# Reworked start-up: bias and selector preparation moved to the Pool engine, loads reissued from the sync queue, and an early square-root activation

A Trainium2 kernel in raw Bass, reviewed for correctness before it was run.

## The reference

~~~python
import numpy as np
import jax
import jax.numpy as jnp
def _softmax(x, axis=-1):
    return jax.nn.softmax(x, axis=axis)
def _gelu(x):
    return jax.nn.gelu(x, approximate=True)
def _silu(x):
    return jax.nn.silu(x)
def _sigmoid(x):
    return jax.nn.sigmoid(x)
def _layernorm(x, axis=-1, eps=1e-05):
    m = jnp.mean(x, axis=axis, keepdims=True)
    v = jnp.var(x, axis=axis, keepdims=True)
    return (x - m) / jnp.sqrt(v + eps)
def _scatter_add(tgt, idx, src, axis=0):
    return tgt.at[idx].add(src)
def _segment_sum(src, seg, n):
    return jax.ops.segment_sum(src, seg, n)
kernel_name = 'mk_gnn_preln_d4_gnn_r32_1defdc'
def setup_inputs(seed: int=0):
    np.random.seed(seed)
    _w = jnp.asarray
    def _rec_inputs():
        import jax
        import jax.numpy as jnp
        _gk = jax.random.key(seed)
        x = -0.0005963 + 1.001 * jax.random.normal(jax.random.fold_in(_gk, 1), (96, 1024), jnp.float32)
        _s = jax.random.randint(jax.random.fold_in(_gk, 2), (768,), 0, 96, jnp.int32)
        _d = jax.random.randint(jax.random.fold_in(_gk, 3), (768,), 0, 96, jnp.int32)
        _loop = jnp.arange(96, dtype=jnp.int32)
        src = jnp.concatenate([_s, _d, _loop])
        dst = jnp.concatenate([_d, _s, _loop])
        _o = jnp.argsort(dst, stable=True)
        src = src[_o]
        dst = dst[_o]
        edge_type_5 = jax.random.randint(jax.random.fold_in(_gk, 13), (1632,), 0, 5, jnp.int32)
        return (x, src, dst, edge_type_5)
    x, src, dst, edge_type_5 = _rec_inputs()
    def _L0_gnn_setup():
        import jax, jax.numpy as jnp
        import numpy as np
        N = 96
        E = 3072
        IN_F = 1024
        OUT_F = 1024
        H = 16
        D = OUT_F // H
        NUM_ETYPES = 4
        def _build_mask(edge_index, edge_type, edge_type_weights, dtype):
            src, dst = (edge_index[0], edge_index[1])
            w = jax.nn.softplus(edge_type_weights)
            mask = jnp.full((N, N), -jnp.inf, dtype=dtype)
            mask = mask.at[src, dst].set(w[edge_type - 1])
            diag = jnp.diagonal(mask)
            idx = jnp.arange(N)
            mask = mask.at[idx, idx].set(jnp.where(jnp.isneginf(diag), w[3], diag))
            return mask
        key = jax.random.key(seed)
        ks = jax.random.split(key, 20)
        p = lambda k, shape: jax.random.normal(k, shape, dtype=jnp.float32) * 0.02
        return {'x': jax.random.normal(ks[0], (N, IN_F), dtype=jnp.float32), 'edge_index': jax.random.randint(ks[1], (2, E), 0, N), 'edge_type': jax.random.randint(ks[2], (E,), 1, NUM_ETYPES + 1), 'edge_type_weights': jnp.ones((NUM_ETYPES,), jnp.float32) + 0.1 * jax.random.normal(ks[3], (NUM_ETYPES,), dtype=jnp.float32), 'wq': p(ks[4], (OUT_F, IN_F)), 'bq': p(ks[5], (OUT_F,)), 'wk': p(ks[6], (OUT_F, IN_F)), 'bk': p(ks[7], (OUT_F,)), 'wv': p(ks[8], (OUT_F, IN_F)), 'bv': p(ks[9], (OUT_F,)), 'wiq': p(ks[10], (OUT_F, OUT_F)), 'biq': p(ks[11], (OUT_F,)), 'wik': p(ks[12], (OUT_F, OUT_F)), 'bik': p(ks[13], (OUT_F,)), 'wiv': p(ks[14], (OUT_F, OUT_F)), 'biv': p(ks[15], (OUT_F,)), 'wo': p(ks[16], (OUT_F, OUT_F)), 'bo': p(ks[17], (OUT_F,))}
    _L0_gnn_all = _L0_gnn_setup()
    _L0_gnn_in = {k: v for k, v in _L0_gnn_all.items() if k in ('edge_type_weights', 'wq', 'bq', 'wk', 'bk', 'wv', 'bv', 'wiq', 'biq', 'wik', 'bik', 'wiv', 'biv', 'wo', 'bo')}
    del _L0_gnn_all
    def _L1_gnn_setup():
        import jax, jax.numpy as jnp
        import numpy as np
        N_NODES = 25000
        N_EDGES = 12500
        D = 1024
        def _sage_layer(h, edge_src, edge_dst, deg_inv, W_self, W_neigh, b):
            msg = h[edge_src]
            agg = jax.ops.segment_sum(msg, edge_dst, num_segments=h.shape[0])
            mean = agg * deg_inv[:, None]
            return h @ W_self + mean @ W_neigh + b
        key = jax.random.key(seed)
        ks = jax.random.split(key, 8)
        s = 1.0 / np.sqrt(D)
        return {'x': jax.random.normal(ks[0], (N_NODES, D), dtype=jnp.float32), 'edge_src': jax.random.randint(ks[1], (N_EDGES,), 0, N_NODES, dtype=jnp.int32), 'edge_dst': jax.random.randint(ks[2], (N_EDGES,), 0, N_NODES, dtype=jnp.int32), 'W_self0': jax.random.normal(ks[3], (D, D), dtype=jnp.float32) * s, 'W_neigh0': jax.random.normal(ks[4], (D, D), dtype=jnp.float32) * s, 'b0': jnp.zeros((D,), dtype=jnp.float32), 'W_self1': jax.random.normal(ks[5], (D, D), dtype=jnp.float32) * s, 'W_neigh1': jax.random.normal(ks[6], (D, D), dtype=jnp.float32) * s, 'b1': jnp.zeros((D,), dtype=jnp.float32)}
    _L1_gnn_all = _L1_gnn_setup()
    _L1_gnn_in = {k: v for k, v in _L1_gnn_all.items() if k in ('W_self0', 'W_neigh0', 'b0', 'W_self1', 'W_neigh1', 'b1')}
    del _L1_gnn_all
    def _L2_gnn_setup():
        import jax, jax.numpy as jnp
        import numpy as np
        N = 625
        E = 10000
        D_IN = 1024
        D_OUT = 1024
        key = jax.random.key(seed)
        k1, k2, k3, k4 = jax.random.split(key, 4)
        x = jax.random.normal(k1, (N, D_IN), dtype=jnp.float32)
        edge_index = jax.random.randint(k2, (2, E), 0, N, dtype=jnp.int64)
        W = jax.random.normal(k3, (D_OUT, D_IN), dtype=jnp.float32) * (1.0 / np.sqrt(D_IN))
        b = jax.random.normal(k4, (D_OUT,), dtype=jnp.float32) * 0.01
        return {'x': x, 'edge_index': edge_index, 'W': W, 'b': b}
    _L2_gnn_all = _L2_gnn_setup()
    _L2_gnn_in = {k: v for k, v in _L2_gnn_all.items() if k in ('W', 'b')}
    del _L2_gnn_all
    def _L3_gnn_setup():
        import jax, jax.numpy as jnp
        import numpy as np
        N_NODES = 50000
        N_EDGES = 50000
        IN_DIM = 1024
        MID_DIM = 256
        def _gcn_conv(x, W, b, src, dst, norm, n):
            xw = x @ W
            msg = xw[src] * norm[:, None]
            out = jax.ops.segment_sum(msg, dst, num_segments=n)
            return out + b
        key = jax.random.key(seed)
        k1, k2, k3, k4 = jax.random.split(key, 4)
        x = jax.random.normal(k1, (N_NODES, IN_DIM), dtype=jnp.float32)
        edge_index = jax.random.randint(k2, (2, N_EDGES), 0, N_NODES, dtype=jnp.int64)
        W1 = jax.random.normal(k3, (IN_DIM, MID_DIM), dtype=jnp.float32) * (2.0 / (IN_DIM + MID_DIM)) ** 0.5
        W2 = jax.random.normal(k4, (MID_DIM, IN_DIM), dtype=jnp.float32) * (2.0 / (MID_DIM + IN_DIM)) ** 0.5
        b1 = jnp.zeros((MID_DIM,), dtype=jnp.float32)
        b2 = jnp.zeros((IN_DIM,), dtype=jnp.float32)
        return {'x': x, 'edge_index': edge_index, 'W1': W1, 'b1': b1, 'W2': W2, 'b2': b2}
    _L3_gnn_all = _L3_gnn_setup()
    _L3_gnn_in = {k: v for k, v in _L3_gnn_all.items() if k in ('W1', 'b1', 'W2', 'b2')}
    del _L3_gnn_all
    return {'x': x, 'src': src, 'dst': dst, 'edge_type_5': edge_type_5, 'L0_gnn_edge_type_weights': _L0_gnn_in['edge_type_weights'], 'L0_gnn_wq': _L0_gnn_in['wq'], 'L0_gnn_bq': _L0_gnn_in['bq'], 'L0_gnn_wk': _L0_gnn_in['wk'], 'L0_gnn_bk': _L0_gnn_in['bk'], 'L0_gnn_wv': _L0_gnn_in['wv'], 'L0_gnn_bv': _L0_gnn_in['bv'], 'L0_gnn_wiq': _L0_gnn_in['wiq'], 'L0_gnn_biq': _L0_gnn_in['biq'], 'L0_gnn_wik': _L0_gnn_in['wik'], 'L0_gnn_bik': _L0_gnn_in['bik'], 'L0_gnn_wiv': _L0_gnn_in['wiv'], 'L0_gnn_biv': _L0_gnn_in['biv'], 'L0_gnn_wo': _L0_gnn_in['wo'], 'L0_gnn_bo': _L0_gnn_in['bo'], 'L1_gnn_W_self0': _L1_gnn_in['W_self0'], 'L1_gnn_W_neigh0': _L1_gnn_in['W_neigh0'], 'L1_gnn_b0': _L1_gnn_in['b0'], 'L1_gnn_W_self1': _L1_gnn_in['W_self1'], 'L1_gnn_W_neigh1': _L1_gnn_in['W_neigh1'], 'L1_gnn_b1': _L1_gnn_in['b1'], 'L2_gnn_W': _L2_gnn_in['W'], 'L2_gnn_b': _L2_gnn_in['b'], 'L3_gnn_W1': _L3_gnn_in['W1'], 'L3_gnn_b1': _L3_gnn_in['b1'], 'L3_gnn_W2': _L3_gnn_in['W2'], 'L3_gnn_b2': _L3_gnn_in['b2']}
def reference(x, src, dst, edge_type_5, L0_gnn_edge_type_weights, L0_gnn_wq, L0_gnn_bq, L0_gnn_wk, L0_gnn_bk, L0_gnn_wv, L0_gnn_bv, L0_gnn_wiq, L0_gnn_biq, L0_gnn_wik, L0_gnn_bik, L0_gnn_wiv, L0_gnn_biv, L0_gnn_wo, L0_gnn_bo, L1_gnn_W_self0, L1_gnn_W_neigh0, L1_gnn_b0, L1_gnn_W_self1, L1_gnn_W_neigh1, L1_gnn_b1, L2_gnn_W, L2_gnn_b, L3_gnn_W1, L3_gnn_b1, L3_gnn_W2, L3_gnn_b2):
    import jax
    import jax.numpy as jnp
    def _L0_gnn_ref(x, edge_index, edge_type, edge_type_weights, wq, bq, wk, bk, wv, bv, wiq, biq, wik, bik, wiv, biv, wo, bo):
        import jax, jax.numpy as jnp
        import numpy as np
        N = 96
        E = 3072
        IN_F = 1024
        OUT_F = 1024
        H = 16
        D = OUT_F // H
        NUM_ETYPES = 4
        def _build_mask(edge_index, edge_type, edge_type_weights, dtype):
            src, dst = (edge_index[0], edge_index[1])
            w = jax.nn.softplus(edge_type_weights)
            mask = jnp.full((N, N), -jnp.inf, dtype=dtype)
            mask = mask.at[src, dst].set(w[edge_type - 1])
            diag = jnp.diagonal(mask)
            idx = jnp.arange(N)
            mask = mask.at[idx, idx].set(jnp.where(jnp.isneginf(diag), w[3], diag))
            return mask
        q = x @ wq.T + bq
        k = x @ wk.T + bk
        v = x @ wv.T + bv
        q2 = (q @ wiq.T + biq).reshape(N, H, D).transpose(1, 0, 2)
        k2 = (k @ wik.T + bik).reshape(N, H, D).transpose(1, 0, 2)
        v2 = (v @ wiv.T + biv).reshape(N, H, D).transpose(1, 0, 2)
        mask = _build_mask(edge_index, edge_type, edge_type_weights, x.dtype)
        scale = 1.0 / np.sqrt(D).astype(np.float32)
        scores = jnp.einsum('hnd,hmd->hnm', q2, k2) * scale + mask[None]
        attn = jax.nn.softmax(scores, axis=-1)
        out = jnp.einsum('hnm,hmd->hnd', attn, v2)
        out = out.transpose(1, 0, 2).reshape(N, OUT_F)
        return out @ wo.T + bo
    def _L1_gnn_ref(x, edge_src, edge_dst, W_self0, W_neigh0, b0, W_self1, W_neigh1, b1):
        import jax, jax.numpy as jnp
        import numpy as np
        N_NODES = 25000
        N_EDGES = 12500
        D = 1024
        def _sage_layer(h, edge_src, edge_dst, deg_inv, W_self, W_neigh, b):
            msg = h[edge_src]
            agg = jax.ops.segment_sum(msg, edge_dst, num_segments=h.shape[0])
            mean = agg * deg_inv[:, None]
            return h @ W_self + mean @ W_neigh + b
        N = x.shape[0]
        deg = jax.ops.segment_sum(jnp.ones_like(edge_dst, dtype=x.dtype), edge_dst, num_segments=N)
        deg_inv = 1.0 / jnp.maximum(deg, 1.0)
        h = jax.nn.relu(_sage_layer(x, edge_src, edge_dst, deg_inv, W_self0, W_neigh0, b0))
        out = _sage_layer(h, edge_src, edge_dst, deg_inv, W_self1, W_neigh1, b1)
        return out
    def _L2_gnn_ref(x, edge_index, W, b):
        import jax, jax.numpy as jnp
        import numpy as np
        N = 625
        E = 10000
        D_IN = 1024
        D_OUT = 1024
        num_nodes = x.shape[0]
        self_idx = jnp.arange(num_nodes, dtype=edge_index.dtype)
        ei = jnp.concatenate([edge_index, jnp.stack([self_idx, self_idx], axis=0)], axis=1)
        row, col = (ei[0], ei[1])
        h = jnp.einsum('nd,od->no', x, W) + b
        deg = jnp.zeros((num_nodes,), dtype=h.dtype).at[row].add(1.0)
        deg_inv_sqrt = deg ** (-0.5)
        norm = deg_inv_sqrt[row] * deg_inv_sqrt[col]
        msg = norm[:, None] * h[col]
        out = jax.ops.segment_sum(msg, row, num_segments=num_nodes)
        return out
    def _L3_gnn_ref(x, edge_index, W1, b1, W2, b2):
        import jax, jax.numpy as jnp
        import numpy as np
        N_NODES = 50000
        N_EDGES = 50000
        IN_DIM = 1024
        MID_DIM = 256
        def _gcn_conv(x, W, b, src, dst, norm, n):
            xw = x @ W
            msg = xw[src] * norm[:, None]
            out = jax.ops.segment_sum(msg, dst, num_segments=n)
            return out + b
        n = x.shape[0]
        loops = jnp.arange(n, dtype=edge_index.dtype)
        src = jnp.concatenate([edge_index[0], loops])
        dst = jnp.concatenate([edge_index[1], loops])
        deg = jax.ops.segment_sum(jnp.ones_like(dst, dtype=x.dtype), dst, num_segments=n)
        dis = jnp.where(deg > 0, jax.lax.rsqrt(jnp.maximum(deg, 1.0)), 0.0)
        norm = dis[src] * dis[dst]
        h = jax.nn.relu(_gcn_conv(x, W1, b1, src, dst, norm, n))
        out = _gcn_conv(h, W2, b2, src, dst, norm, n)
        return out
    edge_index = jnp.stack([src, dst])
    h = jnp.maximum(_layernorm(x, axis=-1), 0.0)
    x = x + _L0_gnn_ref(h, edge_index, edge_type_5, L0_gnn_edge_type_weights, L0_gnn_wq, L0_gnn_bq, L0_gnn_wk, L0_gnn_bk, L0_gnn_wv, L0_gnn_bv, L0_gnn_wiq, L0_gnn_biq, L0_gnn_wik, L0_gnn_bik, L0_gnn_wiv, L0_gnn_biv, L0_gnn_wo, L0_gnn_bo)
    h = jnp.maximum(_layernorm(x, axis=-1), 0.0)
    x = x + _L1_gnn_ref(h, src, dst, L1_gnn_W_self0, L1_gnn_W_neigh0, L1_gnn_b0, L1_gnn_W_self1, L1_gnn_W_neigh1, L1_gnn_b1)
    h = jnp.maximum(_layernorm(x, axis=-1), 0.0)
    x = x + _L2_gnn_ref(h, edge_index, L2_gnn_W, L2_gnn_b)
    h = jnp.maximum(_layernorm(x, axis=-1), 0.0)
    x = x + _L3_gnn_ref(h, edge_index, L3_gnn_W1, L3_gnn_b1, L3_gnn_W2, L3_gnn_b2)
    return x
_drawn_inputs = setup_inputs
def setup_inputs(seed=0):
    import zlib
    import numpy as np
    out = dict(_drawn_inputs(seed))
    spreads = {'L1_gnn_b0': (0.0, 0.1),
     'L1_gnn_b1': (0.0, 0.1),
     'L3_gnn_b1': (0.0, 0.1),
     'L3_gnn_b2': (0.0, 0.1)}
    factors = {'L0_gnn_edge_type_weights': 64.0,
     'L0_gnn_wq': 8.0,
     'L0_gnn_bq': 8.0,
     'L0_gnn_wk': 8.0,
     'L0_gnn_bk': 64.0,
     'L0_gnn_bv': 7.5,
     'L0_gnn_wiq': 8.0,
     'L0_gnn_biq': 64.0,
     'L0_gnn_wik': 8.0,
     'L0_gnn_bik': 64.0,
     'L0_gnn_biv': 4.726,
     'L0_gnn_bo': 2.949,
     'L2_gnn_b': 8.0}
    for name, (base, spread) in spreads.items():
        noise = np.random.default_rng([zlib.crc32(name.encode()), seed]).standard_normal(out[name].shape)
        drawn = base * np.exp(spread * noise) if base else spread * noise
        out[name] = jnp.asarray(drawn.astype(out[name].dtype))
    for name, factor in factors.items():
        out[name] = (out[name] * factor).astype(out[name].dtype)
    return out
~~~

## The kernel before

This version passed the check below.

Parts that the change does not touch are left out, as marked.

~~~python
import concourse.bass as bass
from concourse import mybir
from contextlib import ExitStack
N, D, F = 96, 1024, 256
P = 128
KC = D // P
H, DH = 16, 64
NE, EC = 1632, 17
HB = D // 2
HC = KC // 2
TW = HC * N
SR, BR = 44, 76
LN_EPS = 1e-5
SCALE = 1.0 / DH ** 0.5
NO_EDGE = -1.0e30
TRI = 32768.0
UNITS, UNIT = 50, 2 * D
RAW, RING = 5, 10
Q, K, V, Q2, K2, V2, O, SAGE0, SAGE1, GCN2, GCN3A, GCN3B = range(12)
FIRST_UNIT = {Q: 0, K: 4, V: 8, Q2: 12, K2: 16, V2: 20, O: 24, SAGE0: 28, SAGE1: 36, GCN2: 44, GCN3A: 48, GCN3B: 49}
CHUNKS = 2 * UNITS
BY_DVE = 1
BEFORE = {i: 2 * u for i, u in FIRST_UNIT.items()}
EVENTS = [("h0T", 2), ("eqA", 2), ("eqB", 2), ("qT", 2), ("voids", 1), ("kT", 2), ("keyA", 2), ("keyB", 2),
# ... lines 25 to 35 left out
FILL = bank_fills()
# ... lines 37 to 39 left out
WARM = {"h0T": 18, "h1T": 14, "hiddenT": 2, "h2T": 14, "h3T": 14}
PIECES = [(0, 5), (5, 9), (9, 13), (13, 17)]
ACT_HI = ["h0T", "qT", "kT", "vT", "headsT", "h1T", "mean1T", "hiddenT", "mean2T", "h2T", "h3T", "gT"]
HI_COUNT = {}
for _name in ACT_HI:
    for _j in range(1 if _name == "gT" else 2):
        HI_COUNT[_name, _j] = len(HI_COUNT) + 1
def gnn_kernel(nc, x_in, weights, biases, edges, edge_w, out):
    f32, f32r, bf16, i32 = mybir.dt.float32, mybir.dt.float32r, mybir.dt.bfloat16, mybir.dt.int32
    ALU, ACT, AX = mybir.AluOpType, mybir.ActivationFunctionType, mybir.AxisListType
    ctx = ExitStack()
    with ctx:
        def sb(name, shape, dt=f32):
            return ctx.enter_context(nc.sbuf_tensor(name, shape, dt))
        def sem(name):
            return ctx.enter_context(nc.semaphore(name))
        raw = sb("raw", [P, RAW, 2, D])
        w_hi = sb("w_hi", [P, RING, D], f32r)
        w_lo = sb("w_lo", [P, RING, D], f32r)
        x = sb("x", [N, D])
        h = sb("h", [N, D])
        ev = sb("ev", [N, 2, D])
        a_hi = sb("a_hi", [P, 3, KC, N], f32r)
        a_lo = sb("a_lo", [P, 3, KC, N], f32r)
        q2T = sb("q2T", [P, KC, N])
        k2T = sb("k2T", [P, KC, N])
        S = sb("S", [N, EC, N])
        PT = sb("PT", [N, EC, N])
        onehot = PT[:, :, :].rearrange("p c n -> p (c n)").bitcast(bf16).rearrange("p (k c n) -> p k c n", k=2, c=EC)
        oh_src, oh_dst = onehot[:, 0], onehot[:, 1]
        diag = S
        oh_key = sb("oh_key", [N, EC, N], bf16)
        same = oh_key
        b_parts = sb("b_parts", [BR, D], f32r)
        b_raw = ev[0:BR, 1, :]
        sel = sb("sel", [SR, 12, N], f32r)
        sel_f = S[0:SR, 0:12, :]
        rs = sb("rs", [BR, N], f32r)
        warm = sb("warm", [P, HB], bf16)
        ident = sb("ident", [N, N])
        ident_b = sb("ident_b", [N, N], bf16)
        ones = sb("ones", [N, N])
        ones_b = sb("ones_b", [N, 1], bf16)
        tri_b = sb("tri_b", [N, N], bf16)
        iota_i = sb("iota_i", [N, N], i32)
        iota_f = sb("iota_f", [N, N])
        bcol = sb("bcol", [N, 12])
        edges_i = sb("edges_i", [N, 3, EC], i32)
        edges_f = sb("edges_f", [N, 3, EC])
        src, dst, typ = (edges_f[:, n, :] for n in range(3))
        pair = sb("pair", [N, EC])
        key_i = sb("key_i", [N, EC], i32)
        key = sb("key", [N, EC])
        live = sb("live", [N, EC])
        kmax = sb("kmax", [N, 4, N])
        kind_i = sb("kind_i", [N, 2, N], i32)
        kind = sb("kind", [N, N])
        mterm = sb("mterm", [N, 3, N])
        mask = sb("mask", [N, N])
        ew = sb("ew", [N, 4])
        ews = sb("ews", [N, 4, 4])
        C = sb("C", [N, 2, N])
        deg = sb("deg", [N, 2 * N + 2])
        dis = sb("dis", [N, 2, 2 * N + 2])
        mdeg = sb("mdeg", [N, 2, N])
        A1T = sb("A1T", [N, N])
        A2T = sb("A2T", [N, N])
        A3T = sb("A3T", [N, N])
        atmp = sb("atmp", [N, 4, N])
        stats = sb("stats", [N, 2, 6])
        mv = sb("mv", [N, 2])
        std = sb("std", [N, 2])
        eps = sb("eps", [N, 1])
        scaled_m = sb("scaled_m", [N, 2, N])
        nmax = sb("nmax", [N, 2, H])
        rsum = sb("rsum", [N, 2, H])
        psum = [ctx.enter_context(nc.psum_tensor(f"bank{b}", [P, HB], f32)) for b in range(8)]
        x_loaded = [sem(f"x_loaded{j}") for j in range(2)]
        edges_loaded, biases_loaded, ew_loaded = sem("edges_loaded"), sem("biases_loaded"), sem("ew_loaded")
        raw_loaded = [sem(f"raw_loaded{r}") for r in range(RAW)]
        raw_used = [sem(f"raw_used{r}") for r in range(RAW)]
        hi_ready = sem("hi_ready")
        first_hi = sem("first_hi")
        ring_free = sem("ring_free")
        full = [sem(f"full{b}") for b in range(8)]
        drained = [sem(f"drained{b}") for b in range(8)]
        act_hi = sem("act_hi")
        centered = sem("centered")
        scaled = sem("scaled")
        var_ready, std_ready = sem("var_ready"), sem("std_ready")
        cleared, bias_hi, bias_lo = sem("cleared"), sem("bias_hi"), sem("bias_lo")
        warm_ready, sel_f_ready, sel_ready, ident_ready = sem("warm_ready"), sem("sel_f_ready"), sem("sel_ready"), sem("ident_ready")
        diag_ready, tri_ready, live_ready = sem("diag_ready"), sem("tri_ready"), sem("live_ready")
        onehots_ready, keys_ready = sem("onehots_ready"), sem("keys_ready")
        kind_ready, ew_ready, mask_ready = sem("kind_ready"), sem("ew_ready"), sem("mask_ready")
        mdeg_ready, sdeg_ready, dis_ready = sem("mdeg_ready"), sem("sdeg_ready"), sem("dis_ready")
        A1_ready, A23_ready = sem("A1_ready"), sem("A23_ready")
        max_ready, exp_ready, probs_ready = sem("max_ready"), sem("exp_ready"), sem("probs_ready")
        pool_step, dve_step, act_step = sem("pool_step"), sem("dve_step"), sem("act_step")
        out_ready, stored = sem("out_ready"), sem("stored")
        def tcols(j):
            return slice(j * HC, (j + 1) * HC)
        def hcols(j):
            return slice(j * HB, (j + 1) * HB)
        def tview(b, rows=P, k=HC):
            return psum[b][0:rows, 0:k * N].rearrange("p (c n) -> p c n", n=N)
        block = ctx.enter_context(nc.Block())
        @block.sync
        def _(sp):
            for j in range(2):
                sp.dma_start(x[:, hcols(j)], x_in[:, hcols(j)]).then_inc(x_loaded[j], 16)
            sp.wait_ge(cleared, 1)
            for p in (0, 32, 64):
                sp.dma_start(b_raw[p:p + 12, :], biases).then_inc(biases_loaded, 16)
            def load(u, r):
                sp.dma_start(raw[:, r, :, :].rearrange("p c n -> p (c n)"), weights[u]).then_inc(raw_loaded[r], 16)
            for r in range(RAW):
                load(r, r)
            with sp.Fori(1, UNITS // RAW) as turn:
                for r in range(RAW):
                    sp.wait_ge(raw_used[r], turn * 2)
                    load(turn * RAW + r, r)
            for j in range(2):
                sp.wait_ge(out_ready, j + 1)
                sp.dma_start(out[:, hcols(j)], x[:, hcols(j)]).then_inc(stored, 16)
            sp.wait_ge(stored, 32)
        @block.gpsimd
        def _(pool):
            steps = [0]
            def step(ins):
                steps[0] += 1
                ins.then_inc(pool_step, 1)
                pool.wait_ge(pool_step, steps[0])
            g = nc.gpsimd
            step(g.memset(ident[:, :], 0.0))
            g.affine_select(out=ident[:, :], in_=ident[:, :], compare_op=ALU.not_equal, fill=1.0, base=0,
                            pattern=[[-1, N]], channel_multiplier=1).then_inc(ident_ready, 1)
            step(g.memset(sel_f, 0.0))
            for base in (0, 32):
                ins = g.affine_select(out=sel_f, in_=sel_f, compare_op=ALU.not_equal, fill=1.0, base=base,
                                      pattern=[[1, 12], [0, N]], channel_multiplier=-1)
                if base == 0:
                    step(ins)
                else:
                    ins.then_inc(sel_f_ready, 1)
            pool.wait_ge(bias_hi, 1)
            pool.wait_ge(sel_f_ready, 1)
            g.tensor_tensor(b_parts[32:SR, :], b_raw[32:SR, :], b_parts[32:SR, :].bitcast(f32), ALU.subtract)\
                .then_inc(bias_lo, 1)
            pool.wait_ge(bias_lo, 1)
            step(g.iota(iota_i[:, :], [[1, N]], base=0, channel_multiplier=0))
            step(g.tensor_copy(iota_f[:, :], iota_i[:, :]))
            step(g.iota(key_i[:, :], [[8, EC]], base=1, channel_multiplier=0))
            step(g.tensor_copy(key[:, :], key_i[:, :]))
            pool.wait_ge(edges_loaded, 16)
            step(g.tensor_copy(edges_f[:, :, :], edges_i[:, :, :]))
            step(g.tensor_scalar(pair[:, :], src, float(N), 0.0, ALU.mult, ALU.add))
            step(g.tensor_tensor(pair[:, :], pair[:, :], dst, ALU.add))
            step(g.tensor_tensor(key[:, :], key[:, :], typ, ALU.add))
            pool.wait_ge(sel_ready, 1)
            pool.wait_ge(ident_ready, 1)
            g.tensor_tensor(diag[:, :, :], ident[:, :].unsqueeze(1).to_broadcast([N, EC, N]),
                            pair[:, :].unsqueeze(2).to_broadcast([N, EC, N]), ALU.mult).then_inc(diag_ready, 1)
            step(g.tensor_copy(ident_b[:, :], ident[:, :]))
            step(g.memset(ones[:, :], 1.0))
            step(g.tensor_copy(ones_b[:, :], ones[:, 0:1]))
            step(g.affine_select(out=tri_b[:, :], in_=ones[:, :], compare_op=ALU.is_ge, fill=0.0, base=0,
                                 pattern=[[1, N]], channel_multiplier=-1))
            g.tensor_scalar(tri_b[:, :], tri_b[:, :], TRI, 1.0, ALU.mult, ALU.mult).then_inc(tri_ready, 1)
            step(g.memset(bcol[:, :], 0.0))
            step(g.memset(bcol[:, GCN2:GCN2 + 1], 1.0))
            for c in range(EC):
                g.tensor_scalar(oh_src[:, c, :], iota_f[:, :], src[:, c:c + 1], None, ALU.is_equal)\
                    .then_inc(onehots_ready, 1)
                g.tensor_scalar(oh_dst[:, c, :], iota_f[:, :], dst[:, c:c + 1], None, ALU.is_equal)\
                    .then_inc(onehots_ready, 1)
            pool.wait_ge(onehots_ready, 2 * EC)
            pool.wait_ge(live_ready, 1)
            g.tensor_tensor(oh_key[:, :, :], oh_dst, live[:, :].unsqueeze(2).to_broadcast([N, EC, N]), ALU.mult)\
                .then_inc(keys_ready, 1)
            pool.wait_ge(kind_ready, 1)
            pool.wait_ge(ew_ready, 1)
            none, off, on = (mterm[:, n, :] for n in range(3))
            w = ews[:, 3, :]
            step(g.tensor_scalar(none, kind[:, :], 0.0, None, ALU.is_equal))
            step(g.tensor_tensor(on, none, ident[:, :], ALU.mult))
            step(g.tensor_tensor(off, none, on, ALU.subtract))
            step(g.tensor_scalar(off, off, NO_EDGE, 0.0, ALU.mult, ALU.add))
            step(g.tensor_scalar(on, on, w[:, 3:4], 0.0, ALU.mult, ALU.add))
            step(g.tensor_tensor(mask[:, :], off, on, ALU.add))
            for k, m in ((1, 3), (2, 0), (3, 1), (4, 2), (5, 3)):
                step(g.tensor_scalar(on, kind[:, :], float(k), w[:, m:m + 1], ALU.is_equal, ALU.mult))
                ins = g.tensor_tensor(mask[:, :], mask[:, :], on, ALU.add)
                if k < 5:
                    step(ins)
                else:
                    ins.then_inc(mask_ready, 1)
            pool.wait_ge(mdeg_ready, 1)
            g.tensor_tensor(A1T[:, :], C[:, 0, :], mdeg[:, 1, :], ALU.mult).then_inc(A1_ready, 1)
            pool.wait_ge(dis_ready, 1)
            for k, (cc, AT) in enumerate(((1, A2T), (0, A3T))):
                by = 1 - k
                step(g.tensor_tensor(atmp[:, 2 * k, :], C[:, cc, :], ident[:, :], ALU.add))
                step(g.tensor_tensor(atmp[:, 2 * k + 1, :], atmp[:, 2 * k, :], dis[:, 1, by * N:(by + 1) * N], ALU.mult))
                g.tensor_scalar(AT[:, :], atmp[:, 2 * k + 1, :], dis[:, 1, 2 * N + by:2 * N + by + 1], 0.0,
                                ALU.mult, ALU.add).then_inc(A23_ready, 1)
        @block.scalar
        def _(act):
            a = nc.scalar
            steps, done = [0], [BY_DVE]
            def step(ins):
                steps[0] += 1
                ins.then_inc(act_step, 1)
                act.wait_ge(act_step, steps[0])
            def weights_hi(upto):
                while done[0] < min(upto, CHUNKS):
                    s = done[0]
                    u, c = divmod(s, 2)
                    if c == 0 or s == BY_DVE:
                        act.wait_ge(raw_loaded[u % RAW], 16 * (u // RAW + 1))
                    if s >= RING:
                        act.wait_ge(ring_free, s - RING + 1)
                    a.activation(w_hi[:, s % RING, :], raw[:, u % RAW, c, :], ACT.Copy).then_inc(hi_ready, 1)
                    done[0] += 1
            def wait_full(key):
                b, n = FILL[key]
                act.wait_ge(full[b], n)
                return b
            def copy_out(i, halves=(0, 1), func=ACT.Copy, cols=HB):
                for j in halves:
                    b = wait_full((i, j))
                    a.activation(ev[:, i % 2, j * HB:j * HB + cols], psum[b][0:N, 0:cols], func)\
                        .then_inc(drained[b], 1)
            def acts_hi(name, slot, halves=2, k=HC):
                for j in range(halves):
                    b = wait_full((name, j))
                    a.activation(a_hi[:, slot, j * HC:j * HC + k, :], tview(b, k=k), ACT.Copy).then_inc(act_hi, 1)
            def transposed_out(name, j, tile):
                b = wait_full((name, j))
                a.activation(tile[:, tcols(j), :], tview(b), ACT.Copy).then_inc(drained[b], 1)
            def norm(layer):
                act.wait_ge(var_ready, layer + 1)
                a.activation(std[:, 0:1], mv[:, 1:2], ACT.Sqrt, bias=eps[:, :]).then_inc(std_ready, 1)
            act.dma_start(edges_i[:, :, :], edges).then_inc(edges_loaded, 16)
            act.dma_start(ew[:, :], edge_w.to_broadcast([N, 4])).then_inc(ew_loaded, 16)
            act.wait_ge(cleared, 3)
            norm(0)
            acts_hi("h0T", 0)
            weights_hi(3)
            act.wait_ge(biases_loaded, 48)
            a.activation(b_parts[:, :], b_raw, ACT.Copy).then_inc(bias_hi, 1)
            act.wait_ge(sel_f_ready, 1)
            a.activation(sel[:, :, :], sel_f, ACT.Copy).then_inc(sel_ready, 1)
            weights_hi(BEFORE[K] + 2)
            copy_out(Q)
            weights_hi(BEFORE[V])
            acts_hi("qT", 1)
            weights_hi(BEFORE[V] + 2)
            copy_out(K)
            weights_hi(BEFORE[Q2])
            acts_hi("kT", 2)
            weights_hi(BEFORE[Q2] + 2)
            copy_out(V)
            act.wait_ge(ew_loaded, 16)
            step(a.activation(ews[:, 0, :], ew[:, :], ACT.Abs))
            step(a.activation(ews[:, 1, :], ews[:, 0, :], ACT.Exp, scale=-1.0))
            step(a.activation(ews[:, 2, :], ews[:, 1, :], ACT.Ln, bias=1.0))
            weights_hi(BEFORE[K2])
            acts_hi("vT", 0)
            weights_hi(BEFORE[K2] + 2)
            copy_out(Q2)
            weights_hi(BEFORE[V2])
            transposed_out("q2T", 0, q2T)
            transposed_out("q2T", 1, q2T)
            weights_hi(BEFORE[V2] + 2)
            copy_out(K2)
            weights_hi(BEFORE[V2] + 3)
            transposed_out("k2T", 0, k2T)
            weights_hi(BEFORE[V2] + 5)
            for p in range(4):
                act.wait_ge(max_ready, p + 1)
                for hh in range(4 * p, 4 * p + 4):
                    a.activation(S[:, hh, :], S[:, hh, :], ACT.Exp, bias=nmax[:, 1, hh:hh + 1],
                                 accum_out=rsum[:, 0, hh:hh + 1]).then_inc(exp_ready, 1)
                weights_hi(BEFORE[V2] + 6 + 2 * p)
            copy_out(V2, (0,))
            for p in (0, 2):
                b = wait_full((f"probsT{p // 2}", p % 2))
                a.activation(PT[:, 4 * p:4 * p + 4, :], tview(b, N), ACT.Copy).then_inc(drained[b], 1)
            acts_hi("headsT", 1)
            weights_hi(BEFORE[SAGE0] + 3)
            norm(1)
            weights_hi(BEFORE[SAGE0] + 4)
            acts_hi("h1T", 2)
            acts_hi("mean1T", 0)
            b, n = FILL["degrees", 0]
            act.wait_ge(drained[b], n)
            a.activation(dis[:, 0, :], deg[:, :], ACT.Sqrt).then_inc(sdeg_ready, 1)
            weights_hi(BEFORE[SAGE1] + 3)
            copy_out(SAGE0, (0,), ACT.Relu)
            weights_hi(BEFORE[SAGE1] + 3)
            acts_hi("hiddenT", 1)
            acts_hi("mean2T", 2)
            weights_hi(BEFORE[GCN2] + 3)
            norm(2)
            weights_hi(BEFORE[GCN2] + 4)
            acts_hi("h2T", 0)
            weights_hi(BEFORE[GCN3A] + 3)
            norm(3)
            acts_hi("h3T", 1)
            weights_hi(CHUNKS)
            copy_out(GCN3A, (0,), ACT.Relu, F)
            acts_hi("gT", 2, 1, 2)
        @block.vector
        def _(dve):
            v = nc.vector
            steps, done = [0], [0]
            def step(ins):
                steps[0] += 1
                ins.then_inc(dve_step, 1)
                dve.wait_ge(dve_step, steps[0])
            def weights_lo(upto):
                while done[0] < min(upto, CHUNKS):
                    s = done[0]
                    u, c = divmod(s, 2)
                    if s < BY_DVE:
                        dve.wait_ge(first_hi, s + 1)
                    else:
                        dve.wait_ge(hi_ready, s - BY_DVE + 1)
                    v.tensor_tensor(w_lo[:, s % RING, :], raw[:, u % RAW, c, :], w_hi[:, s % RING, :].bitcast(f32),
                                    ALU.subtract).then_inc(raw_used[u % RAW], 1)
                    done[0] += 1
            def wait_full(key):
                b, n = FILL[key]
                dve.wait_ge(full[b], n)
                return b
            def copy_out(i, j):
                b = wait_full((i, j))
                v.tensor_copy(ev[:, i % 2, hcols(j)], psum[b][0:N, :]).then_inc(drained[b], 1)
            def acts_lo(name, slot, halves=2, k=HC):
                for j in range(halves):
                    b, _ = FILL[name, j]
                    dve.wait_ge(act_hi, HI_COUNT[name, j])
                    v.tensor_tensor(a_lo[:, slot, j * HC:j * HC + k, :], tview(b, k=k),
                                    a_hi[:, slot, j * HC:j * HC + k, :].bitcast(f32), ALU.subtract)\
                        .then_inc(drained[b], 1)
            def transposed_out(name, j, tile):
                b = wait_full((name, j))
                v.tensor_copy(tile[:, tcols(j), :], tview(b)).then_inc(drained[b], 1)
            def residual(i):
                for j in range(2):
                    b = wait_full((i, j))
                    v.tensor_tensor(x[:, hcols(j)], psum[b][0:N, :], x[:, hcols(j)], ALU.add).then_inc(drained[b], 1)
                    dve.wait_ge(drained[b], FILL[i, j][1])
                    ins = v.bn_stats(stats[:, j, :], x[:, hcols(j)])
                    if j == 1:
                        step(ins)
                    else:
                        ins.then_inc(dve_step, 1)
                        steps[0] += 1
            def norm(layer, matrices):
                v.bn_aggr(mv[:, :], stats[:, :, :].rearrange("p a b -> p (a b)")).then_inc(var_ready, 1)
                dve.wait_ge(var_ready, layer + 1)
                v.tensor_scalar(h[:, hcols(0)], x[:, hcols(0)], mv[:, 0:1], 0.0, ALU.subtract, ALU.max)\
                    .then_inc(centered, 1)
                dve.wait_ge(std_ready, layer + 1)
                step(v.reciprocal(std[:, 1:2], std[:, 0:1]))
                for n, M in enumerate(matrices):
                    v.tensor_scalar(scaled_m[:, n, :], M[:, :], std[:, 1:2], None, ALU.mult).then_inc(scaled, 1)
                    if n == 0:
                        v.tensor_scalar(h[:, hcols(1)], x[:, hcols(1)], mv[:, 0:1], 0.0, ALU.subtract, ALU.max)\
                            .then_inc(centered, 1)
            v.memset(b_raw, 0.0).then_inc(cleared, 1)
            v.memset(warm[:, :], 0.0).then_inc(warm_ready, 1)
            v.memset(rs[:, :].bitcast(f32), 0.0).then_inc(cleared, 1)
            v.memset(eps[:, :], LN_EPS).then_inc(cleared, 1)
            for j in range(2):
                dve.wait_ge(x_loaded[j], 16)
                step(v.bn_stats(stats[:, j, :], x[:, hcols(j)]))
            dve.wait_ge(ident_ready, 1)
            norm(0, (ident,))
            dve.wait_ge(raw_loaded[0], 16)
            for s in range(BY_DVE):
                v.tensor_copy(w_hi[:, s, :], raw[:, 0, s, :]).then_inc(first_hi, 1)
            weights_lo(BY_DVE)
            acts_lo("h0T", 0)
            weights_lo(BEFORE[K] + 4)
            def mark_same(name, p):
                c0, c1 = PIECES[p]
                b = wait_full((name, p % 2))
                v.tensor_tensor(same[:, c0:c1, :], tview(b, N, c1 - c0),
                                pair[:, c0:c1].unsqueeze(2).to_broadcast([N, c1 - c0, N]), ALU.is_equal)\
                    .then_inc(drained[b], 1)
            dve.wait_ge(diag_ready, 1)
            mark_same("eqA", 0)
            mark_same("eqA", 1)
            weights_lo(BEFORE[K] + 6)
            mark_same("eqB", 2)
            mark_same("eqB", 3)
            weights_lo(BEFORE[V])
            acts_lo("qT", 1)
            weights_lo(BEFORE[V] + 3)
            b = wait_full(("voids", 0))
            v.tensor_scalar(live[:, :], psum[b][0:N, 0:EC], 0.0, None, ALU.is_equal).then_inc(drained[b], 1)
            dve.wait_ge(drained[b], FILL["voids", 0][1])
            v.tensor_tensor(live[:, :], live[:, :], key[:, :], ALU.mult).then_inc(live_ready, 1)
            weights_lo(BEFORE[Q2])
            acts_lo("kT", 2)
            def last_keys(name, p):
                c0, c1 = PIECES[p]
                b = wait_full((name, p % 2))
                v.tensor_reduce(out=kmax[:, p, :], in_=tview(b, N, c1 - c0).rearrange("p c d -> p d c"), axis=AX.X,
                                op=ALU.max).then_inc(drained[b], 1)
            weights_lo(BEFORE[Q2] + 4)
            last_keys("keyA", 0)
            last_keys("keyA", 1)
            weights_lo(BEFORE[Q2] + 5)
            last_keys("keyB", 2)
            last_keys("keyB", 3)
            for p in range(4):
                b, n = FILL[("keyA", "keyB")[p // 2], p % 2]
                dve.wait_ge(drained[b], n)
            step(v.tensor_tensor(kmax[:, 0:2, :], kmax[:, 0:2, :], kmax[:, 2:4, :], ALU.max))
            step(v.tensor_tensor(kmax[:, 0, :], kmax[:, 0, :], kmax[:, 1, :], ALU.max))
            step(v.tensor_copy(kind_i[:, 0, :], kmax[:, 0, :]))
            step(v.tensor_scalar(kind_i[:, 1, :], kind_i[:, 0, :], 7, None, ALU.bitwise_and))
            v.tensor_copy(kind[:, :], kind_i[:, 1, :]).then_inc(kind_ready, 1)
            dve.wait_ge(act_step, 3)
            v.scalar_tensor_tensor(ews[:, 3, :], ew[:, :], 0.0, ews[:, 2, :], ALU.max, ALU.add).then_inc(ew_ready, 1)
            weights_lo(BEFORE[Q2] + 7)
            b = wait_full(("counts", 0))
            v.tensor_copy(C[:, :, :], tview(b, N, 2)).then_inc(drained[b], 1)
            weights_lo(BEFORE[K2])
            acts_lo("vT", 0)
            weights_lo(BEFORE[K2] + 4)
            b = wait_full(("degrees", 0))
            step(v.tensor_scalar(mdeg[:, 0, :], psum[b][0:N, 0:N], 1.0, None, ALU.max))
            v.reciprocal(mdeg[:, 1, :], mdeg[:, 0, :]).then_inc(mdeg_ready, 1)
            v.tensor_scalar(deg[:, :], psum[b][0:N, 0:2 * N + 2], 1.0, None, ALU.add).then_inc(drained[b], 1)
            weights_lo(BEFORE[V2] + 3)
            transposed_out("k2T", 1, k2T)
            weights_lo(BEFORE[V2] + 4)
            dve.wait_ge(mask_ready, 1)
            for p in range(4):
                name = f"scores{p // 2}"
                b = wait_full((name, p % 2))
                heads = slice(4 * p, 4 * p + 4)
                v.scalar_tensor_tensor(S[:, heads, :], tview(b, N), SCALE,
                                       mask[:, :].unsqueeze(1).to_broadcast([N, 4, N]), ALU.mult, ALU.add)\
                    .then_inc(drained[b], 1)
                dve.wait_ge(drained[b], FILL[name, p % 2][1])
                step(v.reduce_max(nmax[:, 0, heads], S[:, heads, :], AX.X))
                v.tensor_scalar(nmax[:, 1, heads], nmax[:, 0, heads], -1.0, None, ALU.mult).then_inc(max_ready, 1)
            for p in range(4):
                weights_lo(BEFORE[V2] + 5 + 2 * p)
                heads = slice(4 * p, 4 * p + 4)
                dve.wait_ge(exp_ready, 4 * p + 4)
                step(v.reciprocal(rsum[:, 1, heads], rsum[:, 0, heads]))
                v.tensor_tensor(S[:, heads, :], S[:, heads, :],
                                rsum[:, 1, heads].unsqueeze(2).to_broadcast([N, 4, N]), ALU.mult)\
                    .then_inc(probs_ready, 1)
            weights_lo(BEFORE[O] + 3)
            copy_out(V2, 1)
            for p in (1, 3):
                b = wait_full((f"probsT{p // 2}", p % 2))
                v.tensor_copy(PT[:, 4 * p:4 * p + 4, :], tview(b, N)).then_inc(drained[b], 1)
            acts_lo("headsT", 1)
            weights_lo(BEFORE[SAGE0] + 2)
            residual(O)
            dve.wait_ge(A1_ready, 1)
            norm(1, (ident, A1T))
            weights_lo(BEFORE[SAGE0] + 4)
            acts_lo("h1T", 2)
            acts_lo("mean1T", 0)
            dve.wait_ge(sdeg_ready, 1)
            v.reciprocal(dis[:, 1, :], dis[:, 0, :]).then_inc(dis_ready, 1)
            weights_lo(BEFORE[SAGE0] + 8)
            b = wait_full(("rowsum", 0))
            for p in (0, 32):
                step(v.tensor_copy(rs[p:p + 12, :], psum[b][0:12, 0:N]))
            v.tensor_tensor(rs[64:76, :], psum[b][0:12, 0:N], rs[0:12, :].bitcast(f32), ALU.subtract)\
                .then_inc(drained[b], 1)
            weights_lo(BEFORE[SAGE1] + 2)
            b = wait_full((SAGE0, 1))
            v.tensor_scalar(ev[:, SAGE0 % 2, hcols(1)], psum[b][0:N, :], 0.0, None, ALU.max).then_inc(drained[b], 1)
            weights_lo(BEFORE[SAGE1] + 3)
            acts_lo("hiddenT", 1)
            acts_lo("mean2T", 2)
            weights_lo(BEFORE[GCN2] + 2)
            residual(SAGE1)
            dve.wait_ge(A23_ready, 2)
            norm(2, (A2T,))
            weights_lo(BEFORE[GCN2] + 4)
            acts_lo("h2T", 0)
            weights_lo(BEFORE[GCN3A] + 2)
            residual(GCN2)
            norm(3, (A3T,))
            weights_lo(BEFORE[GCN3A] + 3)
            acts_lo("h3T", 1)
            weights_lo(CHUNKS)
            acts_lo("gT", 2, 1, 2)
            for j in range(2):
# ... lines 542 to 544 left out
        def _(pe):
# ... lines 546 to 555 left out
            def bias(i, opens=True):
                halves, cols = (1, F) if i == GCN3A else (2, HB)
                for j in range(halves):
                    b = refill((i, j))
                    if i == GCN2:
                        if j == 0:
                            wait_drained(("rowsum", 0))
                        lhs, rows = rs[:, :], BR
                    else:
                        lhs, rows = sel[:, i, :], SR
                    ins = t.matmul(psum[b][0:N, 0:cols], lhs, b_parts[0:rows, j * HB:j * HB + cols], start=opens,
                                   stop=False)
                    if owed[0]:
                        ins.then_inc(ring_free, 1)
                        owed[0] = False
            def keep_warm(name, count):
                b = refill((name, 0))
                for _ in range(count):
                    t.matmul(psum[b][0:N, :], warm[:, 0:N], warm[:, :], start=True, stop=True)
            def wait_high(key):
                pe.wait_ge(act_hi, HI_COUNT[key])
            def product(i, slot, ready, first=0, last=True, begin=0, end=KC, opens=False):
# ... lines 578 to 584 left out
                while k < end:
# ... lines 586 to 600 left out
                    elif last and k == KC - 2:
# ... lines 602 to 611 left out
                        k += 2
                    else:
                        wait_split(g0 + k)
                        for n in range(3):
# ... lines 616 to 619 left out
            def wait_split(g):
                u, c = divmod(g, 2)
                pe.wait_ge(raw_used[u % RAW], 2 * (u // RAW) + c + 1)
            def transpose(name, tile, j):
                b = refill((name, j))
# ... lines 625 to 642 left out
            def compare_pairs(name, p):
# ... lines 644 to 647 left out
                t.matmul(o.rearrange("p (c n) -> p c n", n=N), ident_b[:, :],
                         tri_b[:, :].unsqueeze(1).to_broadcast([N, c1 - c0, N]), start=False, stop=True)\
                    .then_inc(full[b], 1)
            def pair_keys(name, p):
# ... lines 652 to 656 left out
                ins.then_inc(full[b], 1)
            pe.wait_ge(warm_ready, 1)
            keep_warm("h0T", WARM["h0T"])
            pe.wait_ge(scaled, 1)
            aggregate("h0T", h, scaled_m[:, 0, :], layer=0)
            product(Q, 0, "h0T", end=6, last=False, opens=True)
            pe.wait_ge(sel_ready, 1)
            pe.wait_ge(bias_lo, 1)
            bias(Q, opens=False)
            product(Q, 0, "h0T", begin=6)
            pe.wait_ge(ident_ready, 1)
            bias(K)
            product(K, 0, "h0T", end=2, last=False)
# ... lines 670 to 808 left out
WEIGHTS = [("L0_gnn_wq", True), ("L0_gnn_wk", True), ("L0_gnn_wv", True), ("L0_gnn_wiq", True), ("L0_gnn_wik", True),
# ... lines 810 to 812 left out
BIASES = ["L0_gnn_bq", "L0_gnn_bk", "L0_gnn_bv", "L0_gnn_biq", "L0_gnn_bik", "L0_gnn_biv", "L0_gnn_bo", "L1_gnn_b0",
          "L1_gnn_b1", "L2_gnn_b", "L3_gnn_b1", "L3_gnn_b2"]
def kernel(**inputs):
# ... lines 816 to 819 left out
    for name, transposed in WEIGHTS:
        w = np.asarray(inputs[name])
        w = w.T if transposed else w
        rows, cols = w.shape
        per = UNIT // cols
# ... lines 825 to 827 left out
    for n, name in enumerate(BIASES):
        b = np.asarray(inputs[name])
        biases[n, :b.shape[0]] = b
    edges = np.stack([np.asarray(inputs[k]).reshape(EC, N).T for k in ("src", "dst", "edge_type_5")], axis=1)
    arrays = {
        "x": np.ascontiguousarray(inputs["x"]), "weights": np.concatenate(units), "biases": biases,
        "edges": np.ascontiguousarray(edges), "edge_w": np.asarray(inputs["L0_gnn_edge_type_weights"]).reshape(1, 4),
    }
    nc = bacc.Bacc("TRN2", target_bir_lowering=False, num_devices=1)
    args = [nc.dram_tensor(f"in_{k}", a.shape, mybir.dt.from_np(a.dtype), kind="ExternalInput").ap()
            for k, a in arrays.items()]
    args.append(nc.dram_tensor("out_x", (N, D), mybir.dt.float32, kind="ExternalOutput").ap())
# ... lines 840 to 843 left out
~~~

## The change

The change shortens the time before the first matrix product. The Scalar engine no longer issues the edge loads or converts the biases and the selector. Pool does those conversions, and the sync queue issues all loads, with the first weight unit and the edges ahead of the biases. A throwaway `Sqrt` on `eps` brings in the activation table while the layer-norm statistics are still being computed. The Vector engine splits the first activations before it forms the low part of the first weight chunk.

~~~diff
--- before.py
+++ after.py
@@ -109,8 +109,9 @@
         stats = sb("stats", [N, 2, 6])
         mv = sb("mv", [N, 2])
         std = sb("std", [N, 2])
         eps = sb("eps", [N, 1])
+        early = sb("early", [N, 1])
         scaled_m = sb("scaled_m", [N, 2, N])
         nmax = sb("nmax", [N, 2, H])
         rsum = sb("rsum", [N, 2, H])
         psum = [ctx.enter_context(nc.psum_tensor(f"bank{b}", [P, HB], f32)) for b in range(8)]
@@ -125,11 +126,11 @@
         drained = [sem(f"drained{b}") for b in range(8)]
         act_hi = sem("act_hi")
         centered = sem("centered")
         scaled = sem("scaled")
-        var_ready, std_ready = sem("var_ready"), sem("std_ready")
-        cleared, bias_hi, bias_lo = sem("cleared"), sem("bias_hi"), sem("bias_lo")
-        warm_ready, sel_f_ready, sel_ready, ident_ready = sem("warm_ready"), sem("sel_f_ready"), sem("sel_ready"), sem("ident_ready")
+        eps_ready, var_ready, std_ready = sem("eps_ready"), sem("var_ready"), sem("std_ready")
+        cleared, bias_lo = sem("cleared"), sem("bias_lo")
+        warm_ready, sel_ready, ident_ready = sem("warm_ready"), sem("sel_ready"), sem("ident_ready")
         diag_ready, tri_ready, live_ready = sem("diag_ready"), sem("tri_ready"), sem("live_ready")
         onehots_ready, keys_ready = sem("onehots_ready"), sem("keys_ready")
         kind_ready, ew_ready, mask_ready = sem("kind_ready"), sem("ew_ready"), sem("mask_ready")
         mdeg_ready, sdeg_ready, dis_ready = sem("mdeg_ready"), sem("sdeg_ready"), sem("dis_ready")
@@ -147,14 +148,17 @@
         @block.sync
         def _(sp):
             for j in range(2):
                 sp.dma_start(x[:, hcols(j)], x_in[:, hcols(j)]).then_inc(x_loaded[j], 16)
+            def load(u, r):
+                sp.dma_start(raw[:, r, :, :].rearrange("p c n -> p (c n)"), weights[u]).then_inc(raw_loaded[r], 16)
+            load(0, 0)
+            sp.dma_start(edges_i[:, :, :], edges).then_inc(edges_loaded, 16)
             sp.wait_ge(cleared, 1)
             for p in (0, 32, 64):
                 sp.dma_start(b_raw[p:p + 12, :], biases).then_inc(biases_loaded, 16)
-            def load(u, r):
-                sp.dma_start(raw[:, r, :, :].rearrange("p c n -> p (c n)"), weights[u]).then_inc(raw_loaded[r], 16)
-            for r in range(RAW):
+            sp.dma_start(ew[:, :], edge_w.to_broadcast([N, 4])).then_inc(ew_loaded, 16)
+            for r in range(1, RAW):
                 load(r, r)
             with sp.Fori(1, UNITS // RAW) as turn:
                 for r in range(RAW):
                     sp.wait_ge(raw_used[r], turn * 2)
@@ -177,14 +181,12 @@
             step(g.memset(sel_f, 0.0))
             for base in (0, 32):
                 ins = g.affine_select(out=sel_f, in_=sel_f, compare_op=ALU.not_equal, fill=1.0, base=base,
                                       pattern=[[1, 12], [0, N]], channel_multiplier=-1)
-                if base == 0:
-                    step(ins)
-                else:
-                    ins.then_inc(sel_f_ready, 1)
-            pool.wait_ge(bias_hi, 1)
-            pool.wait_ge(sel_f_ready, 1)
+                step(ins)
+            g.tensor_copy(sel[:, :, :], sel_f).then_inc(sel_ready, 1)
+            pool.wait_ge(biases_loaded, 48)
+            step(g.tensor_copy(b_parts[:, :], b_raw))
             g.tensor_tensor(b_parts[32:SR, :], b_raw[32:SR, :], b_parts[32:SR, :].bitcast(f32), ALU.subtract)\
                 .then_inc(bias_lo, 1)
             pool.wait_ge(bias_lo, 1)
             step(g.iota(iota_i[:, :], [[1, N]], base=0, channel_multiplier=0))
@@ -279,18 +281,13 @@
                 a.activation(tile[:, tcols(j), :], tview(b), ACT.Copy).then_inc(drained[b], 1)
             def norm(layer):
                 act.wait_ge(var_ready, layer + 1)
                 a.activation(std[:, 0:1], mv[:, 1:2], ACT.Sqrt, bias=eps[:, :]).then_inc(std_ready, 1)
-            act.dma_start(edges_i[:, :, :], edges).then_inc(edges_loaded, 16)
-            act.dma_start(ew[:, :], edge_w.to_broadcast([N, 4])).then_inc(ew_loaded, 16)
-            act.wait_ge(cleared, 3)
+            act.wait_ge(eps_ready, 1)
+            a.activation(early[:, :], eps[:, :], ACT.Sqrt)
             norm(0)
             acts_hi("h0T", 0)
             weights_hi(3)
-            act.wait_ge(biases_loaded, 48)
-            a.activation(b_parts[:, :], b_raw, ACT.Copy).then_inc(bias_hi, 1)
-            act.wait_ge(sel_f_ready, 1)
-            a.activation(sel[:, :, :], sel_f, ACT.Copy).then_inc(sel_ready, 1)
             weights_hi(BEFORE[K] + 2)
             copy_out(Q)
             weights_hi(BEFORE[V])
             acts_hi("qT", 1)
@@ -408,21 +405,20 @@
                     v.tensor_scalar(scaled_m[:, n, :], M[:, :], std[:, 1:2], None, ALU.mult).then_inc(scaled, 1)
                     if n == 0:
                         v.tensor_scalar(h[:, hcols(1)], x[:, hcols(1)], mv[:, 0:1], 0.0, ALU.subtract, ALU.max)\
                             .then_inc(centered, 1)
+            v.memset(eps[:, :], LN_EPS).then_inc(eps_ready, 1)
+            v.memset(warm[:, :], 0.0).then_inc(warm_ready, 1)
             v.memset(b_raw, 0.0).then_inc(cleared, 1)
-            v.memset(warm[:, :], 0.0).then_inc(warm_ready, 1)
-            v.memset(rs[:, :].bitcast(f32), 0.0).then_inc(cleared, 1)
-            v.memset(eps[:, :], LN_EPS).then_inc(cleared, 1)
+            step(v.memset(rs[:, :].bitcast(f32), 0.0))
             for j in range(2):
                 dve.wait_ge(x_loaded[j], 16)
                 step(v.bn_stats(stats[:, j, :], x[:, hcols(j)]))
             dve.wait_ge(ident_ready, 1)
             norm(0, (ident,))
             dve.wait_ge(raw_loaded[0], 16)
             for s in range(BY_DVE):
                 v.tensor_copy(w_hi[:, s, :], raw[:, 0, s, :]).then_inc(first_hi, 1)
-            weights_lo(BY_DVE)
             acts_lo("h0T", 0)
             weights_lo(BEFORE[K] + 4)
             def mark_same(name, p):
                 c0, c1 = PIECES[p]
~~~

## The check

The check is the build for the chip, then a run in the instruction-level simulator with its race detector on. The run must end, and the outputs must be finite and agree with the reference within bounds. The ways it can end:

A. it passes
B. a data race: two accesses to the same memory (SBUF, PSUM or DRAM) that nothing orders, a PSUM bank conflict among them
C. a semaphore race: a wait that different increments can meet, or an increment or clear that is not ordered with a wait and can change what the wait sees
D. deadlock or hang: instructions wait on each other for ever, whether the build finds the cycle, the simulator stops, or the run times out
E. NaN or inf turns up in an output or on the way
F. wrong values: finite, but they differ from the reference by more than the check allows
G. a read of memory that was never written or still holds another tile's data, or an access out of bounds
H. the build refuses the kernel: no space, an operand or instruction that the hardware rules do not allow, or a check of the builder such as low-precision accumulation
I. the chip stops the program with an error

## The review, before the run

**Bias staging, `b_raw` = `ev[0:BR, 1, :]`.** The chain is now the DVE memset, `cleared`, SP, three DMAs, `biases_loaded`, then Pool. `cleared` has exactly one increment, from that memset, and SP waits for 1. Three DMAs of 16 make 48, so `pool.wait_ge(biases_loaded, 48)` needs all of them. Rows 12:32 and 44:64 hold the memset zeros, ordered through SP's wait.

The hi copy into `b_parts` is wrapped in `step`, so the subtract on rows 32:44 sees it complete. `bias_lo` therefore covers both writes, and PE keeps `pe.wait_ge(bias_lo, 1)` before `bias(Q)`.

The next writer of `ev[:, 1, :]` is ACT in `copy_out(K)`. It waits on `full` for a group that PE issues after its `bias_lo` wait, so Pool's reads are finished. ACT no longer needs its own wait on `biases_loaded`.

**Selector.** `sel_f` lies in `S`. The memset and both `affine_select` calls are stepped, then the copy raises `sel_ready`. Pool waits on `sel_ready` before writing `diag`, which is also `S`. PE waits on it before the first bias product.

**`eps`, `rs`, `warm`, `early`.**
- `eps_ready` is raised by the memset and awaited before both Sqrt uses.
- `rs` is cleared under `step`. Only DVE writes it later, and PE reads it after the rowsum bank is drained.
- `warm_ready` keeps its meaning.
- `early` has one writer and no reader, so it needs no semaphore.
- The early `Sqrt` relies on the default zero bias, as `a.activation(dis[:, 0, :], deg[:, :], ACT.Sqrt)` already did. It runs sooner.

**Loads.** `load(0, 0)` and `range(1, RAW)` still fill each slot once before the loop, so `turn * 2` and `16 * (u // RAW + 1)` are unchanged. Pool waits for `edges_loaded` at 16. ACT waits for `ew_loaded` at 16, and DVE reads `ew` after `act_step` 3.

**Removed `weights_lo(BY_DVE)`.** Chunk 0 is now split by `weights_lo(BEFORE[K] + 4)`, which still starts at s=0 and waits on `first_hi`.

For a cycle, `acts_lo("h0T", 0)` would have to depend on chunk 0's low part. It waits on `act_hi`, which needs `acts_hi("h0T", 0)`. That needs PE's `aggregate`, which needs `centered` and `scaled` from `norm(0)`, already issued. ACT's `weights_hi(3)` comes after `acts_hi` and needs only loaded slots. `ring_free` first matters at s=10. No cycle appears.

`raw_used` increments keep their order. `wait_split` on PE counts them directly and does not rely on where `acts_lo("h0T", 0)` stands in DVE's order. Part of `product` is not shown, so a use of chunk 0 that leaned on the old DVE order cannot be excluded by reading, but `wait_split` makes it unlikely.

**Pool deadlock.** Pool formerly waited for ACT through `bias_hi`. Now it waits only for DMAs that depend on an early DVE memset. DVE needs `ident_ready`, which Pool raises before any of this.

**Space and types.** The listed SBUF tensors come to about 205,000 bytes per partition. The Trainium skill's SBUF page gives roughly 208 KiB usable, so four more bytes fit. Semaphores fall by one. Copy shapes match at [44, 12, 96] and [76, 1024]. Pool already wrote f32r into `b_parts` with `tensor_tensor`, and DVE already rounds f32 to f32r with `tensor_copy`.

**Numerics.** `sel` is 0 or 1 and exact. The low part subtracts the stored hi, so a different rounding on Pool is compensated, provided the copy does round to f32r.

**Least trusted place:** `step(g.tensor_copy(b_parts[:, :], b_raw))`, the first full bias rounding on Pool. The early Sqrt's constant bias comes second.

Chances: A 90%, B 3%, C 1%, D 2%, E 0.5%, F 1.5%, G 0.5%, H 1.3%, I 0.2%.

Forecast: A

## The result

The version passed the check.

## Which parts matter

Each of these was run through the same check:

- the change without its part at lines 412 to 424 (from `v.memset(b_raw, 0.0).then_inc(cleared, 1)`) of the kernel before: deadlocked ("DeadlockException: Deadlock detected! / simulate(): machine quiescent with 30 timeline(s) still parked — deadlock: /   core 0 I-1071: parked on SemWait { wait: SyncWait { sync_type: semaphore, id: 136, ant_name: Some("scaled"), wait_mode: sem_ge_imm, wait_value: Some(1), wait_reg: None }, receive_overhead_ns: 12 }")

## Why

The version passed, so the ordering described here held in the run. Only one variant was run besides it.

**The new `eps_ready` chain, which the variant tests.** In the scalar block `act.wait_ge(eps_ready, 1)` comes first, before the early `Sqrt` and before `norm(0)`. In the vector block the only increment is `v.memset(eps[:, :], LN_EPS).then_inc(eps_ready, 1)`, now the first instruction there. It waits for nothing, so the scalar engine always gets past.

The variant restored the old memset group and kept the rest. That group raises `cleared` for `eps` and never `eps_ready`, so the scalar engine stops at its first wait. On the vector engine, `norm(0)` raises `var_ready` and writes the first half of `h`. It then stops at `dve.wait_ge(std_ready, layer + 1)`, because the `Sqrt` that raises `std_ready` stands after the scalar engine's wait.

The increments of `scaled` stand after that vector wait. PE is past `keep_warm` and sits at `pe.wait_ge(scaled, 1)`. The deadlock text shows a wait on `scaled` for the value 1 and does not name the engine; that it is PE's, and the chain from there back to `eps_ready`, are read from the code. The variant also restored `weights_lo(BY_DVE)`, which stands after the stopped point and cannot be the cause.

**Bias rows.** `cleared` now has one increment, from the `b_raw` memset, and SP waits for 1 before the three DMAs. Pool waits for `biases_loaded` 48, which is 3 × 16. The hi copy is inside `step`, so the subtract on rows 32:44 reads finished values and `bias_lo` stands for all of `b_parts`. A wait of 16 or 32 would not have covered all three row bands (not run).

`b_raw` is `ev[0:BR, 1, :]`, which `copy_out(K)` overwrites. PE passes `pe.wait_ge(bias_lo, 1)` before `bias(K)`, so K's banks cannot be full until Pool has finished with `b_raw`.

**Selector.** Both `affine_select` calls are stepped, and the copy raises `sel_ready`. `diag` is another name for `S`, which also holds `sel_f`. Pool's own `pool.wait_ge(sel_ready, 1)` stands before the write of `diag`, and PE waits on the same semaphore before the first bias product.

**Step counts.** `early` is not wrapped in `step`. `dve.wait_ge(act_step, 3)` means Abs, Exp and Ln are done. Had the early `Sqrt` used `step`, 3 would have been reached after Exp, and the vector engine could have read `ews[:, 2, :]` before Ln wrote it (not run). The `rs` memset uses `dve_step`, whose expected values come from the same counter, so later waits shift with it.

**Loads.** `load(0, 0)` and `range(1, RAW)` still fill each of the five slots once before the loop. The waits on `raw_loaded` and `raw_used` keep their values. `edges_loaded` and `ew_loaded` still get 16 each and are waited for at 16.

**Chunk 0.** Dropping `weights_lo(BY_DVE)` moves the first low part behind `acts_lo("h0T", 0)`. That call depends on `act_hi`, which the scalar engine raises before `weights_hi(3)`. It depends on `aggregate`, not on chunk 0.

**Not settled.** No run isolates the Pool conversions, the DMA order, the early `Sqrt` or the order of chunk 0. The size of the output error is not shown, and no timing is shown.

## On a chip

The pass does not show that the start-up is faster, nor that Pool's rounding of the biases into the `f32r` tile and the early `Sqrt`'s default bias behave the same on the chip. The ScalarE skill page puts a table-set switch at about 2.7 µs, which is what the early `Sqrt` can hide. Nothing shown measures it here.

## The review in hindsight

The forecast was right. The deciding step was to follow each added, recounted or moved semaphore from its increment to its waits: "`eps_ready` is raised by the memset and awaited before both Sqrt uses", `cleared` with a single increment, and `biases_loaded` at 48. The variant run supports the first of these: with the old memset group, which lacks that increment, the kernel deadlocks. The cycle check for the moved chunk 0 was sound too: it followed `acts_lo("h0T", 0)` back to `aggregate` and found no need for chunk 0.

One check was left short. The review says "DVE reads `ew` after `act_step` 3" but does not verify that the new activation leaves that count alone. It does, because `early` is not stepped; that one line should have been counted, as a stepped `early` would have let the wait pass before Ln.

## What to carry to other kernels

When a change splits or renames a start-up semaphore, list its increments and its waits over all engines: a wait whose increment is missing can show up as another engine parked far downstream, as `scaled` did here. Look upstream from the parked wait, engine by engine, until a wait with a missing increment appears, or a wait already on the chain, which is a cycle. For DMA waits, count 16 for each transfer and require the full sum, since the DMA skill page says only the full count means that all data has landed.
